# A change to a kernel

A Trainium2 kernel in raw Bass. Each change is traced through the code before it is run; then its result is given, and at the end why.

## The inputs

The reference program's inputs, by name, type and shape:

~~~text
L0_attn_x: float32 [2, 1024, 128]
L0_attn_Wq: float32 [128, 128]
L0_attn_bq: float32 [128]
L0_attn_Wk: float32 [128, 128]
L0_attn_bk: float32 [128]
L0_attn_Wv: float32 [128, 128]
L0_attn_bv: float32 [128]
L0_attn_Wo: float32 [128, 128]
L0_attn_bo: float32 [128]
L0_attn_attn_scale: float32 [1]
L0_ffn_gate_weight: float32 [32, 128]
L0_ffn_e_score_correction_bias: float32 [32]
L0_ffn_experts_gate_up: float32 [32, 128, 128]
L0_ffn_experts_down: float32 [32, 128, 64]
L0_ffn_shared_gate_w: float32 [128, 128]
L0_ffn_shared_up_w: float32 [128, 128]
L0_ffn_shared_down_w: float32 [128, 128]
~~~

## The kernel

This version passes the check below. Parts that the changes do not touch are left out, as marked.

~~~python
import concourse.bass as bass
from concourse import mybir
from concourse.alu_op_type import AluOpType as ALU
from contextlib import ExitStack
P = 128
B, T, C = 2, 1024, 128
HEADS, D = 16, 8
CHUNK = 64
E, I, TOP_K = 32, 64, 6
N_GROUP, TOPK_GROUP = 8, 4
ROUTE_SCALE = 2.5
EPS = 1e-5
BANK = 512
NTOK = B * T
NT = NTOK // P
NC = NTOK // BANK
KT = T // P
HG = 4
GPB = HEADS // HG
NG = B * GPB
STRIP = P // HG
NS = 3
NPAIR = E // 2
WIDE_G = N_GROUP + 8 - TOPK_GROUP
WIDE_E = E + 8 - TOP_K
NU = NPAIR + 1
ROWS_QK = 48
HALF_ROWS = 64
K_EXP = ROWS_QK + 3
PER_HALF = HG // 2
ONES = float.fromhex("0x1.007f000000000p+0")
PART_QT = ((3, 2, 1, 0), (6, 5, 4))
PART_KEYS = HG * KT // 2
PART_ORDER = (1, 0)
def nth_top(g, part):
    return 2 * g + PART_ORDER.index(part)
# ... lines 37 to 50 left out
def max_entries():
    entries, waiting = [], []
    for g in range(NG):
        for part in PART_ORDER:
            units = [("unit", g, part, cells, half_) for cells in max_cells(part) for half_ in range(2)]
            entries += units[0:TOP_AFTER] + waiting + units[TOP_AFTER:]
            waiting = [("top", g, part, None, None)]
    return entries + waiting
TOP_AFTER = 5
MAX_RING = 3
ENTRIES = max_entries()
NM = sum(2 * len(max_cells(part)) for part in range(2))
READS_THROUGH, TOPS_THROUGH = ([sum(e[0] == kind for e in ENTRIES[:k + 1]) for k in range(len(ENTRIES))]
                               for kind in ("unit", "top"))
FIRST_OF = {e[1]: k for k, e in reversed(list(enumerate(ENTRIES))) if e[0] == "unit"}
TOP_ENTRY = {(e[1], e[2]): k for k, e in enumerate(ENTRIES) if e[0] == "top"}
PART_STARTS = {next(k for k, e in enumerate(ENTRIES) if e[:3] == ("unit", g, part)) for g in range(NG) for part in range(2)}
LAST_OF = {(e[1], e[2]): k for k, e in enumerate(ENTRIES) if e[0] == "unit"}
def blocks():
    lower = [kt for pair in zip(range(KT - 1, KT // 2 - 1, -1), range(KT // 2 - 1, -1, -1)) for kt in pair]
    return [(kt, 1) for kt in range(KT - 1, KT // 2 - 1, -1)] + [(kt, 0) for kt in lower]
BLOCKS = blocks()
NB = len(BLOCKS)
LOWER = KT // 2
QCOLS = [P * (kt + 1) - BANK if h else min(BANK, P * (kt + 1)) for kt, h in BLOCKS]
DIAGONAL = [kt // (KT // 2) == h for kt, h in BLOCKS]
NDIAG = sum(DIAGONAL)
DIAG_BEFORE = [sum(DIAGONAL[:c]) for c in range(NB)]
SLOTS = 4
def exp_units():
    return [(c, js) for c, m in enumerate(QCOLS) for js in (((0, 1),) if 2 * m <= BANK else ((0,), (1,)))]
EXPU = exp_units()
NE = len(EXPU)
EXPS_UP_TO = [sum(u[0] <= c for u in EXPU) for c in range(NB)]
PROJ_BANK = 6
TAIL_BANKS = (6, 7, 5, 4)
RAW_SLOTS = 6
QUAD = 4
CB = 4
FIRST_TAIL = ([("out", 0, t) for t in range(QUAD)] + [("turn", 0, 0), ("proj", 0, 0)]
              + [("out", 1, t) for t in range(QUAD)] + [("turn", 1, 0), ("x1T", 0, 0), ("logit", 0, 0), ("proj", 1, 0),
                                                        ("comb", 0, 0), ("x1T", 1, 0)])
LATE_AT = {2: (0, "logit", 1, 0), 6: (1, "out", 0, 0), 7: (1, "out", 0, 1), 8: (1, "out", 0, 2), 10: (1, "out", 0, 3),
           11: (0, "comb", 1, 0), 12: (1, "turn", 0, 0), 13: (1, "proj", 0, 0), 19: (1, "x1T", 0, 0),
           20: (1, "out", 1, 0), 21: (1, "logit", 0, 0), 22: (1, "out", 1, 1), 25: (1, "out", 1, 2),
           27: (1, "out", 1, 3), 29: (1, "turn", 1, 0), 30: (1, "proj", 1, 0), 31: (1, "comb", 0, 0),
           36: (1, "x1T", 1, 0), 38: (1, "logit", 1, 0), 47: (1, "comb", 1, 0)}
NORM_AT = {15: 2, 32: 3}
ROUTER_AT = {4: 1, 23: 2, 40: 3}
SLICES = ((0,), (1, 2), (3,), (4,), (5,), (6,), (7,))
PLACE = {(0, *step): (k % 2, k // 2 + 1) for k, step in enumerate(FIRST_TAIL)}
PLACE.update({step: (2 + n % 2, n // 2 + 1) for n, step in enumerate(LATE_AT.values())})
LAST = -3e38
BIAS_BEHIND = ((0, 0), (0, 2), (1, 1), (2, 1))
POOL_RANK = {"first": 0, "split": 1, "values": 2, "bias": 2, "unit": 3, "mask": 4}
BETWEEN_MASKS = [c for c in range(LOWER, NB) if DIAGONAL[c]][:3]
def attention_order():
    ev = [(g, n) for g in range(NG) for n in range(NE)]
    mm = [(0, k) for k in range(len(ENTRIES))]
    vv = [(g, n) for g in range(NG) for n in range(NB)]
    hop, rows_latency, load = 240, 6500, 7500
    LEAD = 1.5
    t = act = dve = pool = tail_ready = 0.0
    e_done, x_done, m_done, v_done, top_done, masked = {}, {}, {}, {}, {}, {}
    copied = {(-1, 0): 0.0, (-1, 1): 0.0}
    act_todo, pe_order, act_order, masks_before = [], [], [], []
    pool_todo, pool_order, joined = [("first", 0, 0, 0.0, 750)], [], {}
    tt = [(0, n) for n in range(len(FIRST_TAIL))]
# ... lines 119 to 159 left out
    def ready_e():
        k = i["e"]
        g, n = ev[k]
        c = EXPU[n][0]
        out = max(top_done.get((g, BLOCKS[c][1]), 1e18) + rows_latency, x_done.get(ev[k - 2], 1e18) if k >= 2 else 0)
        last = NB * g + c - SLOTS
        if last >= 0:
            out = max(out, v_done.get((last // NB, last % NB), 1e18) - 300)
        return out
    def ready_m():
        k = i["m"]
        kind, g, part, _, _ = ENTRIES[k]
        if k / (NM + 2) - i["e"] / NE > LEAD and i["e"] < len(ev):
            return 1e18
        out = m_done.get(k - MAX_RING, 0)
        if kind == "top":
            out = max(out, joined.get(g, 1e18) if part == 0 else m_done[LAST_OF[g, part]] + hop)
        if g >= NS:
            out = max(out, e_done.get((g - NS, NE - 1), 1e18) + load)
        return out
    def ready_v():
        g, c = vv[i["v"]]
        out = x_done.get((g, EXPS_UP_TO[c] - 1), 1e18)
        if DIAGONAL[c]:
            out = max(out, masked.get((g, c), 1e18))
        if c == 0:
            out = max(out, copied.get((g - 1, 1), 1e18))
        elif c == LOWER:
            out = max(out, copied.get((g, 0), 1e18))
        return out
    def ready_t():
        return tail_ready if i["m"] == len(mm) else 1e18
    while any(i[k] < len(s) for k, s in streams.items()):
        run_act(t)
        run_pool(t)
        ready = [(f(), rank, k) for rank, (k, f, s) in enumerate(
            (("t", ready_t, tt), ("m", ready_m, mm), ("e", ready_e, ev), ("v", ready_v, vv))) if i[k] < len(s)]
# ... lines 197 to 211 left out
        elif k == "m":
            n = i[k]
            kind, g, part, cells, _ = ENTRIES[n]
            if kind == "unit":
                cols = sum(cell[3] for cell in cells)
                t += cols / 3.9 + 100 * sum(cell[5] for cell in cells)
                dve = max(dve, t + hop) + cols / 0.96 + 130
                m_done[n] = dve
                if n - 1 == LAST_OF.get((g - 1, 0)) or n == LAST_OF[NG - 1, 0]:
                    dve += 150
                    joined[g if n == LAST_OF[NG - 1, 0] else g - 1] = dve + hop
            else:
                t += P / 2.4 + 60
                m_done[n] = t + hop + 600
                act_todo.append(("n", g, part, t + hop, 350))
            tail_ready = dve
        elif k == "t":
            kind, q, _ = FIRST_TAIL[i[k]]
            if kind == "x1T":
                masks_before.append(sum(x_done.get((g, EXPS_UP_TO[c] - 1), 1e18) <= x1_ready - 2700
                                        for g in range(NG) for c in range(NB) if DIAGONAL[c]))
            t += {"proj": 900, "logit": 400, "comb": 250}.get(kind, 250)
            tail_ready = t + lag[kind]
            if kind == "proj" and q == 0:
                x1_ready = t + 6200
            elif kind == "logit":
                routed = t + 9000
            elif kind == "comb":
                x1_ready = routed + 5500
            what, q, _ = FIRST_TAIL[i[k] + 1] if i[k] + 1 < len(FIRST_TAIL) else ("", 0, 0)
            if what == "x1T":
                tail_ready = max(tail_ready, x1_ready)
            elif what == "comb":
                tail_ready = max(tail_ready, routed)
            if kind in ("turn", "x1T", "logit", "comb"):
                act_todo.append(("t", 0, i[k], t + hop, 500))
        else:
            g, c = vv[i[k]]
            t += 4 * QCOLS[c] / 2.4 + 80
            v_done[g, c] = t
            if c == LOWER - 1:
                act_todo.append(("c", g, 0, t + hop, 590))
            elif c == NB - 1:
                act_todo.append(("c", g, 1, t + hop, 590))
        pe_order.append((k, *streams[k][i[k]]))
        i[k] += 1
    run_act(1e18)
    run_pool(1e18)
    return pe_order, act_order, pool_order, masks_before, t
def build(nc, a, out):
    f32, bf16, f32r = mybir.dt.float32, mybir.dt.bfloat16, mybir.dt.float32r
    ACT, AX = mybir.ActivationFunctionType, mybir.AxisListType
    ctx = ExitStack()
    with ctx:
        def sb(name, shape, dt):
            return ctx.enter_context(nc.sbuf_tensor(name, shape, dt))
        def sem(name):
            return ctx.enter_context(nc.semaphore(name))
        ident = sb("ident", [P, P], f32)
        ident_of = [sb(f"ident_of_{n}", [P, P], bf16) for n in range(2)]
        mask_of = [sb(f"mask_of_{n}", [P, P], bf16) for n in range(2)]
# ... lines 273 to 293 left out
        stats = sb("stats", [P, NT, 6], f32)
        mv = sb("mv", [P, NT, 2], f32)
        ve, half, rstd = (sb(n, [P, NT], f32) for n in ("ve", "half", "rstd"))
        csum, cs2 = sb("csum", [P, KT], f32), sb("cs2", [P, KT], f32)
        with ExitStack() as early:
            def first(name, shape, dt):
                return early.enter_context(nc.sbuf_tensor(name, shape, dt))
# ... lines 301 to 306 left out
        moT = sb("moT", [P, 2, BANK], f32)
        sg, au, hh = (rows[:, slot, :].bitcast(f32).rearrange("p (s t) -> p s t", t=BANK)
                      for rows, slot in ((rows_q, 2), (rows_k, 2), (rows_q, 0)))
        yy = sb("yy", [P, 2, QUAD, C], f32)
# ... lines 311 to 316 left out
        def piece_of(n):
            at[0] += n
            return work[:, at[0] - n:at[0]]
        sc, sfc, comb, ex = (piece_of(KT * E) for _ in range(4))
# ... lines 321 to 325 left out
        ps = ctx.enter_context(nc.psum_tensor("ps", [P, 8 * BANK], f32))
        def bank(n, cols=BANK, at=0):
            return ps[:, n * BANK + at:n * BANK + at + cols]
        wq_loaded = sem("wq_loaded")
        proj_loaded = sem("proj_loaded")
        xT_loaded = [sem(f"xT_loaded_{n}") for n in range(NC)]
        wv_loaded = sem("wv_loaded")
# ... lines 333 to 342 left out
        parts_ready = sem("parts_ready")
# ... lines 344 to 348 left out
        rows_loaded = [sem(f"rows_loaded_{n}") for n in range(NS)]
# ... lines 350 to 359 left out
        exps_ready = sem("exps_ready")
# ... lines 361 to 370 left out
        stats_ready = sem("stats_ready")
        moments_ready = sem("moments_ready")
        var_ready = sem("var_ready")
        rstd_ready = sem("rstd_ready")
        x1_normed = sem("x1_normed")
# ... lines 376 to 382 left out
        gates_ready, ups_ready = sem("gates_ready"), sem("ups_ready")
# ... lines 384 to 388 left out
        sum_copied = sem("sum_copied")
        sum_by_token = sem("sum_by_token")
        y_summed = sem("y_summed")
        y_ready = sem("y_ready")
        squares_masked = sem("squares_masked")
        out_stored = [sem("out_stored_0"), sem("out_stored_1")]
        tail_read = [sem(f"tail_read_{n}") for n in TAIL_BANKS]
        scr = a["scratch"]
        def pairs(i):
            return i - (i + NU - 1) // NU
        def wait_read(eng, i):
            if i % NU:
                eng.wait_ge(gated_ready, pairs(i + 1))
            else:
                eng.wait_ge(hidden_ready, i + 1)
        MAX_BANK = 5
        VALUES = 4
        def max_bank(k):
            return MAX_BANK + k % MAX_RING
        def maxima_of(plane):
            of = mx[:, plane * PART_KEYS:(plane + 1) * PART_KEYS]
            return of, of.rearrange("p (j q) -> p j q", q=KT // 2)
        def wait_max_bank(pe, k):
            if ENTRIES[k][0] == "unit":
                pe.wait_ge(max_read, READS_THROUGH[k])
            else:
                pe.wait_ge(tops_copied, TOPS_THROUGH[k])
        ACC, BACK = 6, 7
        BACK_AT = {48: 0, 53: 1, 58: 2}
        SUM_AT = {at + 2: n for at, n in BACK_AT.items()}
        STORE_AT = {at + 9: n for at, n in SUM_AT.items() if n < NC - 2}
        ROOTS = ((2, 2 * QUAD), (3, 3 * QUAD), *((4 + n, QUAD * n) for n in range(NC)))
        def place(step):
            which, count = PLACE[step]
            return tail_read[which], count, bank(TAIL_BANKS[which])
        def wait_step(eng, step):
            read, count, _ = place(step)
            eng.wait_ge(read, count)
        def load_row_tensor(eng, g, which):
            b, r = g // GPB, slice((g % GPB) * STRIP, (g % GPB + 1) * STRIP)
            s, dst = g % NS, (rows_q, rows_k)[which]
            for half_ in range(2):
# ... lines 431 to 438 left out
                for row, n, src in spans:
                    eng.dma_start(dst[at + row:at + row + n, s, :], src).then_inc(rows_loaded[s], 16)
        ROWS_ALL = 12 * 16
        MAX_ROWS_ALL = 2 * 16
# ... lines 443 to 445 left out
        def _(sp):
            def load_chunk(n):
                sp.dma_start(xT[:, n * BANK:(n + 1) * BANK],
                             a["xT"][:, n * BANK:(n + 1) * BANK]).then_inc(xT_loaded[n], 16)
# ... lines 450 to 454 left out
            sp.dma_start(bk[:, :], a["bk"]).then_inc(proj_loaded, 16)
            sp.dma_start(wv[:, :], a["wvT"]).then_inc(wv_loaded, 16)
            for n in range(1, NC):
                load_chunk(n)
# ... lines 459 to 462 left out
            sp.dma_start(bvr[:, :], a["bv"].to_broadcast([P, C])).then_inc(v_consts_loaded, 16)
            sp.dma_start(ident[:, :], a["ident"]).then_inc(v_consts_loaded, 16)
            def load_rows(g):
                if g == GPB:
                    sp.wait_ge(parts_stored[1], 16 * NC)
                load_row_tensor(sp, g, 0)
                load_row_tensor(sp, g, 1)
            def store_parts(n):
                q_or_k, n4 = n % 2, n // 2
                sp.wait_ge(parts_ready, n + 1)
                half_batch = slice((n4 % 2) * BANK, (n4 % 2 + 1) * BANK)
                sp.dma_start(scr[q_or_k, n4 // 2][:, :, half_batch].rearrange("h c t -> c h t"),
                             parts[:, n, :, :]).then_inc(parts_stored[n4 // 2], 16)
            for n in range(NC):
                store_parts(n)
            sp.wait_ge(parts_stored[0], 16 * NC)
            sp.wait_ge(slot0_cleared, 2)
            load_row_tensor(sp, 0, 0)
            sp.wait_ge(rows_loaded[0], ROWS_ALL)
            for n in range(NC, 2 * NC):
                store_parts(n)
# ... lines 484 to 490 left out
            def load_unit(u):
                if u >= RAW_SLOTS:
                    sp.wait_ge(unit_split_steps, 2 * (u - RAW_SLOTS + 1))
                sp.dma_start(w_raw[:, u % RAW_SLOTS, :],
                             a["unitT"][:, u, 0:2 * P]).then_inc(unit_loaded[u % RAW_SLOTS], 16)
# ... lines 496 to 508 left out
            def store_output(n):
                sp.wait_ge(y_ready, QUAD * (n + 1))
                sp.dma_start(out[n * BANK:(n + 1) * BANK, :].rearrange("(t p) c -> p t c", p=P),
                             yy[:, n % 2, :, :]).then_inc(out_stored[n % 2], 16)
            u = 0
            for g in range(NG):
# ... lines 515 to 520 left out
                if 1 <= g <= NG - NS:
                    sp.wait_ge(exp_scores, NE * g)
                    load_rows(g + NS - 1)
                for _ in range(3):
                    if u < NU:
                        load_unit(u)
                        u += 1
            sp.wait_ge(exp_scores, NE * (NG - 2))
            for n in range(NC):
                sp.wait_ge(comb_stored[n], 16)
# ... lines 531 to 543 left out
            for s in range(2):
                sp.wait_ge(out_stored[s], 16 * NC // 2)
        @block.gpsimd
        def _(pool):
# ... lines 548 to 556 left out
            def values(g):
                pool.wait_ge(v_consts_loaded, 16 * 2)
                pool.wait_ge(v_ready, 2 * (g // GPB + 1))
                if g >= 2:
                    pool.wait_ge(values_used, NB * (g - 1))
                c0 = (g % GPB) * STRIP
                src = V[:, (g // GPB) * KT:(g // GPB + 1) * KT, c0:c0 + STRIP]
                bias = bvr[:, c0:c0 + STRIP].rearrange("p (j d) -> p j d", d=D)
                pool.tensor_tensor(Vg[:, g % 2, :, :, 0:D], src.rearrange("p k (j d) -> p k j d", d=D),
                                   bias.unsqueeze(1).to_broadcast([P, KT, HG, D]), ALU.add).then_inc(values_ready, 1)
                pool.wait_ge(values_ready, g + 1)
            def mask(g, c):
                pool.wait_ge(exps_ready, NE * g + EXPS_UP_TO[c])
                at = QCOLS[c] - P
                v = probs[:, c % SLOTS, :, :]
# ... lines 572 to 580 left out
            def split_unit(u):
                pool.wait_ge(unit_loaded[u % RAW_SLOTS], 16 * (u // RAW_SLOTS + 1))
                pool.tensor_copy(w_hi[:, u, :], w_raw[:, u % RAW_SLOTS, :]).then_inc(unit_split_steps, 1)
                pool.wait_ge(unit_split_steps, 2 * u + 1)
                pool.tensor_tensor(w_lo[:, u, :], w_raw[:, u % RAW_SLOTS, :], w_hi[:, u, :],
                                   ALU.subtract).then_inc(unit_split_steps, 1)
                pool.wait_ge(unit_split_steps, 2 * u + 2)
            def root(n, at, k):
                pool.wait_ge(var_ready, n + 1)
                pool.tensor_tensor(rstd[:, at:at + k], ve[:, at:at + k], half[:, at:at + k],
                                   ALU.pow).then_inc(rstd_ready, 1)
                pool.wait_ge(rstd_ready, n + 1)
            def split_top(g, part):
                if g >= 1:
# ... lines 595 to 598 left out
                pool.wait_ge(max_split_steps, n + 1)
                pool.tensor_tensor(mr[:, part, :], top, mh[:, part, 0, :], ALU.subtract).then_inc(max_split_steps, 1)
                pool.wait_ge(max_split_steps, n + 2)
                pool.tensor_copy(mh[:, part, 1, :], mr[:, part, :]).then_inc(max_split_steps, 1)
                pool.wait_ge(max_split_steps, n + 3)
                pool.tensor_tensor(mh[:, part, 2, :], mr[:, part, :], mh[:, part, 1, :],
                                   ALU.subtract).then_inc(max_split, 1)
            def begin():
                values(0)
            def bias(n):
                pool.wait_ge(tail_consts_loaded, 16 * 5)
                quad = x[:, QUAD * n:QUAD * (n + 1), :]
                pool.tensor_tensor(quad, quad, bob[:, :].unsqueeze(1).to_broadcast([P, QUAD, C]),
                                   ALU.add).then_inc(x_biased, 1)
                pool.wait_ge(x_biased, n + 1)
# ... lines 614 to 634 left out
        def _(act):
# ... lines 636 to 638 left out
            for n in range(2 * NC):
                act.wait_ge(proj_done, n + 1)
                if n >= 2:
                    act.wait_ge(parts_ready, n - 1)
                how = dict(scale=scale[:, 0:1], bias=bqs[:, 0:1]) if n % 2 == 0 else dict(bias=bk[:, 0:1])
                act.activation(q32[:, n % 2, :], bank(PROJ_BANK + n % 2), ACT.Identity, **how).then_inc(proj_copied, 1)
                act.activation(parts[:, n, 0, :], bank(PROJ_BANK + n % 2), ACT.Identity, **how).then_inc(proj_copied, 1)
            act.wait_ge(parts_stored[0], 16 * NC)
            act.wait_ge(slot0_cleared, 2)
            load_row_tensor(act, 0, 1)
            for n in range(NC):
                act.wait_ge(v_projected, n + 1)
                act.copy(V[:, 4 * n:4 * n + 4, :], bank(n).rearrange("p (t c) -> p t c", c=C)).then_inc(v_ready, 1)
            def exponentials(g, n):
                c, js = EXPU[n]
                cols, per = QCOLS[c], len(js)
                act.wait_ge(exp_scores, NE * g + n + 1)
                if NB * g + c >= SLOTS:
                    act.wait_ge(values_used, NB * g + c - SLOTS + 1)
# ... lines 658 to 661 left out
                else:
                    src, dst = src[:, :, 0:cols], dst[:, :, js[0], :]
                act.activation(dst, src, ACT.Exp).then_inc(exps_ready, 1)
            def copy_top(g, part):
                k = TOP_ENTRY[g, part]
                if g >= 1:
                    act.wait_ge(max_split, nth_top(g, part) - 1)
                act.wait_ge(tops_ready, nth_top(g, part) + 1)
                act.activation(mn[:, part, :], bank(max_bank(k), P)[0:PART_KEYS, :], ACT.Copy,
                               scale=-1.0).then_inc(tops_copied, 1)
            def copy_output(g, second):
                h = 0 if second else 1
                act.wait_ge(values_used, NB * g + (NB if second else LOWER))
                act.copy(oT[:, g, h * BANK:(h + 1) * BANK], bank(VALUES)).then_inc(output_copied[h], 1)
            def tail_step(step):
                b, kind, q, _ = step
                n, (o, count, src) = 2 * b + q, place(step)
                if kind == "turn":
                    act.wait_ge(out_by_channel, n + 1)
                    act.copy(attT[:, :], src).then_inc(o, 1)
                elif kind == "x1T":
                    act.wait_ge(x1_by_channel, n + 1)
                    if n == 0:
                        act.wait_ge(values_ready, NG)
                    act.copy(x1hi[:, n * BANK:(n + 1) * BANK], src).then_inc(x1_high, 1)
                elif kind == "logit":
                    act.wait_ge(logits_ready, n + 1)
                    if b:
                        act.wait_ge(comb_ready, q + 1)
                    act.activation(ex[:, q * QUAD * E:(q + 1) * QUAD * E], src[:, 0:QUAD * E], ACT.Exp,
                                   scale=-1.0).then_inc(o, 1)
                elif kind == "comb":
                    act.wait_ge(comb_by_expert, n + 1)
                    cols = slice(n * BANK, (n + 1) * BANK)
                    act.copy(combT[:, cols], src[0:E, :]).then_inc(o, 1)
                    act.wait_ge(o, count)
                    act.dma_start(a["weights"][:, cols], combT[:, cols]).then_inc(comb_stored[n], 16)
            def gate(i):
                act.wait_ge(gates_ready, i + 1)
                if i >= 2:
                    wait_read(act, i - 2)
                act.activation(sg[:, i % 2, :], bank(i % 2), ACT.Silu).then_inc(silu_ready, 1)
            for kind, g, n in act_order:
                if kind == "x":
# ... lines 706 to 715 left out
            def expert_sum(n):
                act.wait_ge(down_done, NU * (n + 1))
                if n >= 2:
                    act.wait_ge(sum_by_token, n - 1)
                act.copy(moT[:, n % 2, :], bank(ACC)).then_inc(sum_copied, 1)
            for i in range(NC * NU + 1):
                if i >= NU and i % NU == 2:
# ... lines 723 to 729 left out
        def _(dve):
            for at in (HALF_ROWS // 2, 3 * HALF_ROWS // 2):
                dve.memset(rows_k[at:at + HALF_ROWS // 2, 0, :].bitcast(f32), ONES).then_inc(slot0_cleared, 1)
            for n in range(2 * NC):
                s = n % 2
                dve.wait_ge(proj_copied, 2 * n + 2)
                dve.tensor_tensor(r32[:, s, :], q32[:, s, :], parts[:, n, 0, :], ALU.subtract).then_inc(split_steps, 1)
                dve.wait_ge(split_steps, 2 * n + 1)
                dve.tensor_copy(parts[:, n, 1, :], r32[:, s, :]).then_inc(split_steps, 1)
                dve.wait_ge(split_steps, 2 * n + 2)
                dve.tensor_tensor(parts[:, n, 2, :], r32[:, s, :], parts[:, n, 1, :],
                                  ALU.subtract).then_inc(parts_ready, 1)
            def reduce(k):
                _, g, part, cells, half_ = ENTRIES[k]
# ... lines 744 to 753 left out
                else:
                    dst = maxima_of(part if first else 2)[1][:, j:j + per, qt % (KT // 2)]
                dve.tensor_reduce(dst, src, AX.X, ALU.max).then_inc(max_read, 1)
                if k - 1 == LAST_OF.get((g - 1, 0)) or k == LAST_OF[NG - 1, 0]:
                    dve.wait_ge(max_read, READS_THROUGH[k if k == LAST_OF[NG - 1, 0] else k - 1])
                    dve.tensor_tensor(maxima_of(0)[0], maxima_of(0)[0], maxima_of(2)[0],
                                      ALU.max).then_inc(max_joined, 1)
# ... lines 761 to 765 left out
            dve.wait_ge(gate_split, 1)
            dve.tensor_tensor(gate_lo[:, :], gate_w[:, :], gate_hi[:, :], ALU.subtract).then_inc(gate_split, 1)
            dve.wait_ge(x_biased, NC)
            steps = [0]
            def steps_before(n):
                steps[0] += n
                return steps[0] - n
            def output(step):
                b, _, q, i = step
                t, (done, _, src) = KT * b + QUAD * q + i, place(step)
                o = src.rearrange("p (h e) -> p h e", e=STRIP)
                dve.wait_ge(out_by_token, t + 1)
                dve.reciprocal(rec[:, t % 2, :], o[:, :, D]).then_inc(sums_inverted, 1)
                dve.wait_ge(sums_inverted, t + 1)
                if i == 0 and t:
                    dve.wait_ge(out_by_channel, 2 * b + q)
                if t == 0:
                    dve.wait_ge(v_ready, NC)
                dve.tensor_tensor(att[:, i * C:(i + 1) * C].rearrange("p (h d) -> p h d", d=D), o[:, :, 0:D],
                                  rec[:, t % 2, :].unsqueeze(2).to_broadcast([P, HEADS, D]),
                                  ALU.mult).then_inc(done, 1)
            def residual(step):
                n, (done, _, src) = 2 * step[0] + step[2], place(step)
                dve.wait_ge(projected, n + 1)
                quad = x[:, QUAD * n:QUAD * (n + 1), :]
                dve.tensor_tensor(quad, src.rearrange("p (t c) -> p t c", c=C), quad, ALU.add).then_inc(done, 1)
            def statistics(step):
                n = 2 * step[0] + step[2]
                wait_step(dve, step)
                for t in range(QUAD * n, QUAD * (n + 1)):
                    dve.bn_stats(stats[:, t, :], x[:, t, :]).then_inc(stats_ready, 1)
            def aggregate(n, before):
                dve.wait_ge(stats_ready, before + QUAD)
                for t in range(QUAD * n, QUAD * (n + 1)):
                    dve.bn_aggr(mv[:, t, :], stats[:, t, :]).then_inc(moments_ready, 1)
                dve.wait_ge(moments_ready, before + QUAD)
                quad = slice(QUAD * n, QUAD * (n + 1))
                dve.tensor_scalar(ve[:, quad], mv[:, quad, 1], EPS, None, ALU.add).then_inc(var_ready, 1)
            def first_norm(n, before):
                dve.wait_ge(rstd_ready, before + 1)
                for t in range(QUAD * n, QUAD * (n + 1)):
                    dve.tensor_scalar(x[:, t, :], x[:, t, :], mv[:, t, 0:1], rstd[:, t:t + 1],
                                      ALU.subtract, ALU.mult).then_inc(x1_normed, 1)
            def x1_low(step):
                n, (done, _, src) = 2 * step[0] + step[2], place(step)
                dve.wait_ge(x1_high, n + 1)
                cols = slice(n * BANK, (n + 1) * BANK)
                dve.tensor_tensor(x1lo[:, cols], src, x1hi[:, cols], ALU.subtract).then_inc(done, 1)
            sc3, sfc3 = (v.rearrange("p (t e) -> p t e", e=E) for v in (sc, sfc))
            per = E // N_GROUP
            def router(chunk, n):
# ... lines 817 to 841 left out
                elif n == 3:
# ... lines 843 to 851 left out
                    dve.tensor_tensor(msk[:, tiles, 0:E].rearrange("p t (g e) -> p t g e", e=per),
                                      sfc[:, flat].rearrange("p (t g e) -> p t g e", e=per, g=N_GROUP),
                                      keep[:, tiles, :].unsqueeze(3).to_broadcast([P, per_tile, N_GROUP, per]),
                                      ALU.mult).then_inc(router_steps, 1)
                elif n == 4:
                    dve.wait_ge(router_steps, steps_before(per_tile))
# ... lines 858 to 865 left out
                elif n == 6:
# ... lines 867 to 870 left out
                    dve.wait_ge(router_steps, steps_before(1))
                    dve.tensor_tensor(comb[:, flat], comb[:, flat], sc[:, flat], ALU.mult).then_inc(router_steps, 1)
                elif n == 7:
                    dve.wait_ge(router_steps, steps_before(1))
# ... lines 875 to 880 left out
                    dve.scalar_tensor_tensor(comb3[:, tiles, :], comb3[:, tiles, :], ROUTE_SCALE,
                                             cs2[:, tiles].unsqueeze(2).to_broadcast([P, per_tile, E]),
                                             ALU.mult, ALU.mult).then_inc(comb_ready, 1)
            def late(at):
                step = LATE_AT.get(at - 1)
                if step is not None and step[1] == "out":
                    output(step)
                elif step is not None and step[1] == "proj":
                    residual(step)
                elif step is not None and step[1] == "x1T":
                    x1_low(step)
                for first_at, n in NORM_AT.items():
                    if at == first_at:
                        statistics((n // 2, "proj", n % 2, 0))
                    elif at == first_at + 1:
                        aggregate(n, QUAD * n)
                    elif at == first_at + 3:
                        first_norm(n, n)
                for first_at, n in ROUTER_AT.items():
                    if 0 <= at - first_at < len(SLICES):
                        for part in SLICES[at - first_at]:
                            router(n, part)
            for q in range(2):
                if q == 0:
                    for t in range(QUAD):
                        output((0, "out", 0, t))
                residual((0, "proj", q, 0))
                statistics((0, "proj", q, 0))
                aggregate(q, QUAD * q)
                if q == 0:
                    for t in range(QUAD):
                        output((0, "out", 1, t))
                first_norm(q, q)
                x1_low((0, "x1T", q, 0))
                if q == 0:
                    for part in range(8):
                        router(0, part)
            def second_sum(n):
                dve.wait_ge(sum_by_token, n + 1)
                if n >= 2:
                    dve.wait_ge(out_stored[n % 2], 16 * (n // 2))
                dve.tensor_tensor(yy[:, n % 2, :, :], bank(BACK).rearrange("p (t c) -> p t c", c=C),
                                  x[:, QUAD * n:QUAD * (n + 1), :], ALU.add).then_inc(y_summed, 1)
            def second_norm(n, step):
                if step == 0:
                    second_sum(n)
                elif step == 1:
                    dve.wait_ge(y_summed, n + 1)
                    for t in range(QUAD * n, QUAD * (n + 1)):
                        dve.bn_stats(stats[:, t, :], yy[:, n % 2, t % QUAD, :]).then_inc(stats_ready, 1)
                elif step == 2:
                    aggregate(n, QUAD * (4 + n))
                else:
                    dve.wait_ge(rstd_ready, (4 + n) + 1)
                    for t in range(QUAD * n, QUAD * (n + 1)):
                        y = yy[:, n % 2, t % QUAD, :]
                        dve.tensor_scalar(y, y, mv[:, t, 0:1], rstd[:, t:t + 1], ALU.subtract,
                                          ALU.mult).then_inc(y_ready, 1)
            for i in range(NC * NU):
                n, u = i // NU, i % NU
                late(i)
                for first_at, m in SUM_AT.items():
                    if i - first_at in (0, 1, 2, 4):
                        second_norm(m, i - first_at)
                dve.wait_ge(silu_ready, i + 1)
                dve.wait_ge(ups_ready, i + 1)
                if i >= 2:
                    dve.wait_ge(down_done, i - 1)
                if u:
                    dve.tensor_tensor(au[:, i % 2, :], bank(2 + i % 2), sg[:, i % 2, :],
                                      ALU.mult).then_inc(gated_ready, 1)
                    dve.wait_ge(gated_ready, pairs(i + 1))
                    p = NPAIR * n + u - 1
                    dve.wait_ge(comb_rows_loaded[p % CB], 32 * (p // CB + 1))
                    dve.tensor_tensor(hh[:, i % 2, :], comb_rows[:, p % CB, :], au[:, i % 2, :],
                                      ALU.mult).then_inc(hidden_ready, 1)
                else:
                    dve.tensor_tensor(hh[:, i % 2, :], bank(2 + i % 2), sg[:, i % 2, :],
                                      ALU.mult).then_inc(hidden_ready, 1)
            for step in (0, 1, 2, 4):
                second_norm(NC - 1, step)
        @block.tensor
        def _(pe):
            def project_values(t):
                n = t // QUAD
                mm = pe.matmul(bank(n, P, t % QUAD * P), xT[:, t * P:(t + 1) * P], wv[:, :], start=True, stop=True)
                if t % QUAD == QUAD - 1:
                    mm.then_inc(v_projected, 1)
            pe.wait_ge(wq_loaded, 16)
            for n in range(2 * NC):
                if n == 1:
                    pe.wait_ge(proj_loaded, 64)
                if n % 2 == 0:
                    pe.wait_ge(xT_loaded[n // 2], 16)
                if n >= 2:
                    pe.wait_ge(proj_copied, 2 * (n - 1))
                n4 = n // 2
                pe.matmul(bank(PROJ_BANK + n % 2), (wq, wk)[n % 2][:, :], xT[:, n4 * BANK:(n4 + 1) * BANK],
                          start=True, stop=True).then_inc(proj_done, 1)
                if n == 1:
                    pe.wait_ge(wv_loaded, 16)
                if n >= 1:
                    project_values(2 * n - 2)
                    project_values(2 * n - 1)
            project_values(NT - 2)
            project_values(NT - 1)
            def max_entry(k):
                kind, g, part, cells, half_ = ENTRIES[k]
                s = g % NS
                if k >= MAX_RING:
                    wait_max_bank(pe, k - MAX_RING)
                if kind == "top":
                    if g == 0:
                        pe.wait_ge(v_consts_loaded, 16 * 2)
                    if part == 0:
                        pe.wait_ge(max_joined, g + 1)
                    else:
                        pe.wait_ge(max_read, READS_THROUGH[LAST_OF[g, part]])
                    pe.transpose(bank(max_bank(k), P)[0:PART_KEYS, :], maxima_of(part)[0],
                                 ident[:, :]).then_inc(tops_ready, 1)
                    return
                if k == FIRST_OF[g]:
                    pe.wait_ge(rows_loaded[s], ROWS_ALL * (g // NS + 1))
                    if g == 0:
                        pe.wait_ge(mask_consts_loaded, 16 * 4)
                        pe.wait_ge(proj_copied, 4 * NC)
                r0 = half_ * HALF_ROWS
                for j, qt, k0, m, at, first in cells:
                    q = rows_q[r0:r0 + ROWS_QK, s, j * T + qt * P:j * T + (qt + 1) * P]
                    mm = pe.matmul(bank(max_bank(k), m, at), q,
                                   rows_k[r0:r0 + ROWS_QK, s, j * T + k0:j * T + k0 + m],
                                   start=True, stop=not first, tile_position=(r0, 0))
                    for piece, cols in ((0, CHUNK), (1, P)) if first else ():
                        mm = pe.matmul(bank(max_bank(k), cols, at), ident_of[piece][r0:r0 + HALF_ROWS, :],
                                       mask_of[piece][r0:r0 + HALF_ROWS, 0:cols], start=False, stop=piece == 1,
                                       tile_position=(r0, 0))
                mm.then_inc(max_scores, 1)
            def exp_unit(g, n):
                s = g % NS
# ... lines 1020 to 1025 left out
                if NE * g + n >= 2:
                    pe.wait_ge(exps_ready, NE * g + n - 1)
                for a_, j in enumerate(js):
                    for half_ in range(2):
                        r = slice(half_ * HALF_ROWS, half_ * HALF_ROWS + K_EXP)
                        q0 = j * T + upper * BANK
                        mm = pe.matmul(bank((n % 2) * 2 + half_, cols, a_ * cols),
                                       rows_k[r, s, j * T + kt * P:j * T + (kt + 1) * P],
                                       rows_q[r, s, q0:q0 + cols],
                                       start=True, stop=True, tile_position=(half_ * HALF_ROWS, 0))
                mm.then_inc(exp_scores, 1)
            def values(g, c):
                (kt, upper), cols = BLOCKS[c], QCOLS[c]
                if c == 0:
                    pe.wait_ge(values_ready, g + 1)
                    if g >= 1:
                        pe.wait_ge(output_copied[0], g)
                elif c == LOWER:
                    pe.wait_ge(output_copied[1], g + 1)
                pe.wait_ge(exps_ready, NE * g + EXPS_UP_TO[c])
                if DIAGONAL[c]:
                    pe.wait_ge(squares_masked, 2 * (NDIAG * g + DIAG_BEFORE[c] + 1))
                for j in range(HG):
                    mm = pe.matmul(bank(VALUES, cols)[STRIP * j:STRIP * (j + 1), :],
                                   Vg[:, g % 2, kt, j, :], probs[:, c % SLOTS, j, 0:cols],
                                   start=c in (0, LOWER), stop=c in (LOWER - 1, NB - 1),
                                   tile_position=(0, STRIP * j), skip_group_check=True)
                mm.then_inc(values_used, 1)
            def tail_step(step):
                b, kind, q, i = step
                n, (done, count, dst) = 2 * b + q, place(step)
                if count > 1:
                    pe.wait_ge(done, count - 1)
                elif b == 0 and kind == "out":
                    pe.wait_ge(max_read, NM * NG)
                    pe.wait_ge(tops_copied, 2 * NG)
                else:
                    pe.wait_ge(output_copied[0], NG)
                if kind == "out":
                    if q == 0 and i == 0:
                        for h in range(2):
                            pe.wait_ge(output_copied[h], GPB * (b + 1))
                    t = QUAD * q + i
                    for g in range(GPB):
                        mm = pe.transpose(dst[:, g * P:(g + 1) * P], oT[:, b * GPB + g, t * P:(t + 1) * P],
                                          ident[:, :])
                    mm.then_inc(out_by_token, 1)
                elif kind == "turn":
                    wait_step(pe, (b, "out", q, QUAD - 1))
                    wait_step(pe, (b, "out", q, QUAD - 2))
                    for t in range(QUAD):
                        mm = pe.transpose(dst[:, t * P:(t + 1) * P], att[:, t * C:(t + 1) * C], ident[:, :])
                    mm.then_inc(out_by_channel, 1)
                elif kind == "proj":
                    wait_step(pe, (b, "turn", q, 0))
                    for t in range(QUAD):
                        mm = pe.matmul(dst[:, t * P:(t + 1) * P], attT[:, t * P:(t + 1) * P], wo[:, :],
                                       start=True, stop=True)
                    mm.then_inc(projected, 1)
                elif kind == "x1T":
                    pe.wait_ge(x1_normed, QUAD * (n + 1))
                    for t in range(QUAD):
                        mm = pe.transpose(dst[:, t * P:(t + 1) * P], x[:, QUAD * n + t, :], ident[:, :])
                    mm.then_inc(x1_by_channel, 1)
                elif kind == "logit":
                    wait_step(pe, (b, "x1T", q, 0))
                    pe.wait_ge(gate_split, 2)
                    for t in range(QUAD):
                        cols = slice((QUAD * n + t) * P, (QUAD * n + t + 1) * P)
                        o = dst[:, t * E:(t + 1) * E]
                        pe.matmul(o, x1hi[:, cols], gate_hi[:, :], start=True, stop=False)
                        pe.matmul(o, x1hi[:, cols], gate_lo[:, :], start=False, stop=False)
                        mm = pe.matmul(o, x1lo[:, cols], gate_hi[:, :], start=False, stop=True)
                    mm.then_inc(logits_ready, 1)
                else:
                    pe.wait_ge(comb_ready, n + 1)
                    for t in range(QUAD):
                        mm = pe.transpose(dst[0:E, t * P:(t + 1) * P], comb3[:, QUAD * q + t, :], ident[:, :])
                    mm.then_inc(comb_by_expert, 1)
            def up(i):
                n, u = i // NU, i % NU
                cols = slice(n * BANK, (n + 1) * BANK)
                for half_, dst, ready in ((0, bank(i % 2), gates_ready), (1, bank(2 + i % 2), ups_ready)):
                    if i >= 2 and half_ == 0:
                        pe.wait_ge(silu_ready, i - 1)
                    if i >= 2 and half_ == 1:
                        wait_read(pe, i - 2)
                    w = slice(half_ * P, (half_ + 1) * P)
                    pe.matmul(dst, w_hi[:, u, w], x1hi[:, cols], start=True, stop=False)
                    pe.matmul(dst, w_hi[:, u, w], x1lo[:, cols], start=False, stop=False)
                    pe.matmul(dst, w_lo[:, u, w], x1hi[:, cols], start=False, stop=True).then_inc(ready, 1)
            for kind, g, n in pe_order:
                if kind == "e":
                    exp_unit(g, n)
                elif kind == "m":
                    max_entry(n)
                elif kind == "v":
                    i = n - (NB - 3)
                    if g == NG - 1 and i in (0, 1):
                        if i == 0:
                            pe.wait_ge(unit_split_steps, 2 * NU)
                            pe.wait_ge(exps_ready, NE * NG)
                        up(i)
                    values(g, n)
                else:
                    tail_step((0, *FIRST_TAIL[n]))
            def down(i):
                n, u = i // NU, i % NU
                if i == 0:
                    pe.wait_ge(downs_loaded, 16)
                    wait_step(pe, (0, "comb", 0, 0))
                pe.wait_ge(hidden_ready, i + 1)
                if u == 0 and n >= 1:
                    pe.wait_ge(sum_copied, n)
                pe.matmul(bank(ACC), w_down[:, u, :], hh[:, i % 2, :], start=u == 0,
                          stop=u == NU - 1).then_inc(down_done, 1)
            def back(n):
                pe.wait_ge(sum_copied, n + 1)
                if n == 0:
                    wait_step(pe, (0, "x1T", 1, 0))
                else:
                    pe.wait_ge(y_summed, n)
                for t in range(QUAD):
                    mm = pe.transpose(bank(BACK, P, t * P), moT[:, n % 2, t * P:(t + 1) * P], ident[:, :])
                mm.then_inc(sum_by_token, 1)
            for h in range(2):
                pe.wait_ge(output_copied[h], NG)
            for i in range(NC * NU + 2):
                if 2 <= i < NC * NU:
                    up(i)
                if i in BACK_AT:
                    back(BACK_AT[i])
                if i >= 2:
                    down(i - 2)
                if i in LATE_AT:
                    tail_step(LATE_AT[i])
            back(NC - 1)
def kernel(**inputs):
    import numpy as np
    import ml_dtypes
    import concourse.bacc as bacc
    from concourse import mybir as mb
    from concourse.bass_utils import run_bass_kernel_spmd as run
    v = {k: np.asarray(a) for k, a in inputs.items()}
    def by_depth(w):
        return w.reshape(GPB, HG, D, -1).transpose(0, 2, 1, 3).reshape(C, -1)
    gate_up = v["L0_ffn_experts_gate_up"].reshape(NPAIR, 2, 2, I, C).transpose(4, 0, 2, 1, 3).reshape(C, NPAIR, 2 * P)
    shared = np.concatenate([v["L0_ffn_shared_gate_w"].T, v["L0_ffn_shared_up_w"].T], 1)[:, None, :]
    down = v["L0_ffn_experts_down"].reshape(NPAIR, 2, C, I).transpose(1, 3, 0, 2).reshape(P, NPAIR, C)
    tokens = v["L0_attn_x"].reshape(NTOK, C)
    at = np.arange(P)
    qb, kb = (at // CHUNK * CHUNK)[:, None], (at // CHUNK * CHUNK)[None, :]
    masked = (qb >= kb) & (at[None, :] - at[:, None] - 2 * (kb - qb) >= 1)
    mask = np.where(masked, np.float32(-3e38), np.float32(0)).astype(ml_dtypes.bfloat16)
    arrays = {
        "x": tokens, "xT": tokens.T,
        "wqT": by_depth(v["L0_attn_Wq"]).T, "wkT": by_depth(v["L0_attn_Wk"]).T,
        "wvT": v["L0_attn_Wv"].T, "woT": v["L0_attn_Wo"].T,
        "bq": by_depth(v["L0_attn_bq"]), "bk": by_depth(v["L0_attn_bk"]),
        "bv": v["L0_attn_bv"][None], "bo": v["L0_attn_bo"][None],
        "attn_scale": v["L0_attn_attn_scale"][None],
        "gateT": v["L0_ffn_gate_weight"].T, "ebias": v["L0_ffn_e_score_correction_bias"][None],
        "unitT": np.concatenate([np.concatenate([shared, gate_up], 1),
                                 np.concatenate([v["L0_ffn_shared_down_w"].T[:, None, :], down], 1)], 2),
        "ident": np.eye(P, dtype=np.float32), "ident_bf16": np.eye(P, dtype=ml_dtypes.bfloat16),
        "mask_qk": mask,
    }
    nc = bacc.Bacc("TRN2", target_bir_lowering=False, num_devices=1)
    feeds, a = {}, {}
    for name, array in arrays.items():
        array = np.ascontiguousarray(array)
        feeds[f"in_{name}"] = array
        a[name] = nc.dram_tensor(f"in_{name}", array.shape, mb.dt.from_np(array.dtype), kind="ExternalInput").ap()
    a["scratch"] = nc.dram_tensor("scratch", (2, B, 3, C, T), mb.dt.bfloat16).ap()
    a["weights"] = nc.dram_tensor("weights", (E, NTOK), mb.dt.float32).ap()
    out = nc.dram_tensor("out", (NTOK, C), mb.dt.float32, kind="ExternalOutput").ap()
    build(nc, a, out)
    r = run(nc, [feeds], core_ids=[0])
    return r.results[0]["out"].reshape(B, T, C)
~~~

## The check

Each version is built for the chip and then run in the instruction-level simulator with its race detector on. The run must end, and the outputs must be finite and agree with the reference within bounds. A version can fail by a data race, a semaphore race, a deadlock, NaN or inf, wrong values, a read of memory that it has not written, or a refusal by the build. The simulator fills memory that was never written with NaN and refuses most reads of bytes that still belong to an earlier tile. The race detector takes semaphore waits and drains, with what follows from them, as order. Queue order serves between TensorE's matmuls and transposes, except in the row-tile case below; on another engine it does not order a compute instruction's write after an earlier compute instruction's read, whatever the distance. It also counts as data races, when nothing orders them, two engines on one PSUM bank and 32-partition quadrant, reads included; two matmuls from different row tiles of one tiling mode into one bank and quadrant; and two Pool instructions in which different Q7 cores both read or both write the same 16 partitions, the cores being counted from each operand's start partition. A wait on an engine's compute instruction covers its earlier compute instructions. Most reads of SBUF or PSUM bytes last written under another tensor's name are refused, padding included.

## Change 1, to the kernel above

~~~diff
--- before.py
+++ after.py
@@ -83,6 +83,7 @@
 NE = len(EXPU)
 EXPS_UP_TO = [sum(u[0] <= c for u in EXPU) for c in range(NB)]
 PROJ_BANK = 6
+VALUES_AT_PARTS, VALUES_AT_ROWS = {4: 6, 7: 7, 10: 8}, 13
 TAIL_BANKS = (6, 7, 5, 4)
 RAW_SLOTS = 6
 QUAD = 4
@@ -244,7 +245,7 @@
             elif what == "comb":
                 tail_ready = max(tail_ready, routed)
             if kind in ("turn", "x1T", "logit", "comb"):
-                act_todo.append(("t", 0, i[k], t + hop, 500))
+                act_todo.append(("t", 0, i[k], t + hop + (1500 if kind == "comb" else 0), 500))
         else:
             g, c = vv[i[k]]
             t += 4 * QCOLS[c] / 2.4 + 80
@@ -911,8 +912,8 @@
                     for t in range(QUAD):
                         output((0, "out", 1, t))
                 first_norm(q, q)
-                x1_low((0, "x1T", q, 0))
                 if q == 0:
+                    x1_low((0, "x1T", 0, 0))
                     for part in range(8):
                         router(0, part)
             def second_sum(n):
@@ -957,8 +958,17 @@
                 else:
                     dve.tensor_tensor(hh[:, i % 2, :], bank(2 + i % 2), sg[:, i % 2, :],
                                       ALU.mult).then_inc(hidden_ready, 1)
-            for step in (0, 1, 2, 4):
-                second_norm(NC - 1, step)
+                if i == 1:
+                    x1_low((0, "x1T", 1, 0))
+            dve.wait_ge(sum_by_token, NC)
+            for t in range(QUAD):
+                dve.bn_stats(stats[:, NT - QUAD + t, :], bank(BACK, P, t * P)).then_inc(stats_ready, 1)
+            aggregate(NC - 1, QUAD * (4 + NC - 1))
+            dve.wait_ge(out_stored[(NC - 1) % 2], 16 * ((NC - 1) // 2))
+            dve.wait_ge(rstd_ready, 4 + NC)
+            for t in range(NT - QUAD, NT):
+                dve.tensor_scalar(yy[:, (NC - 1) % 2, t % QUAD, :], bank(BACK, P, t % QUAD * P), mv[:, t, 0:1],
+                                  rstd[:, t:t + 1], ALU.subtract, ALU.mult).then_inc(y_ready, 1)
         @block.tensor
         def _(pe):
             def project_values(t):
@@ -977,13 +987,13 @@
                 n4 = n // 2
                 pe.matmul(bank(PROJ_BANK + n % 2), (wq, wk)[n % 2][:, :], xT[:, n4 * BANK:(n4 + 1) * BANK],
                           start=True, stop=True).then_inc(proj_done, 1)
-                if n == 1:
-                    pe.wait_ge(wv_loaded, 16)
-                if n >= 1:
-                    project_values(2 * n - 2)
-                    project_values(2 * n - 1)
-            project_values(NT - 2)
-            project_values(NT - 1)
+            pe.wait_ge(wv_loaded, 16)
+            for t in range(NT):
+                if t in VALUES_AT_PARTS:
+                    pe.wait_ge(parts_ready, VALUES_AT_PARTS[t])
+                if t == VALUES_AT_ROWS:
+                    pe.wait_ge(rows_loaded[0], ROWS_ALL // 3)
+                project_values(t)
             def max_entry(k):
                 kind, g, part, cells, half_ = ENTRIES[k]
                 s = g % NS
@@ -1102,10 +1112,11 @@
                     for t in range(QUAD):
                         mm = pe.transpose(dst[0:E, t * P:(t + 1) * P], comb3[:, QUAD * q + t, :], ident[:, :])
                     mm.then_inc(comb_by_expert, 1)
-            def up(i):
+            def up(i, halves=(0, 1)):
                 n, u = i // NU, i % NU
                 cols = slice(n * BANK, (n + 1) * BANK)
-                for half_, dst, ready in ((0, bank(i % 2), gates_ready), (1, bank(2 + i % 2), ups_ready)):
+                for half_ in halves:
+                    dst, ready = ((bank(i % 2), gates_ready), (bank(2 + i % 2), ups_ready))[half_]
                     if i >= 2 and half_ == 0:
                         pe.wait_ge(silu_ready, i - 1)
                     if i >= 2 and half_ == 1:
@@ -1124,8 +1135,11 @@
                     if g == NG - 1 and i in (0, 1):
                         if i == 0:
                             pe.wait_ge(unit_split_steps, 2 * NU)
+                            pe.wait_ge(exps_ready, NE * NG - 1)
+                            up(0, (0,))
+                            up(1, (0,))
                             pe.wait_ge(exps_ready, NE * NG)
-                        up(i)
+                        up(i, (1,))
                     values(g, n)
                 else:
                     tail_step((0, *FIRST_TAIL[n]))
@@ -1148,6 +1162,17 @@
                 for t in range(QUAD):
                     mm = pe.transpose(bank(BACK, P, t * P), moT[:, n % 2, t * P:(t + 1) * P], ident[:, :])
                 mm.then_inc(sum_by_token, 1)
+            def residual_first():
+                pe.wait_ge(y_summed, NC - 1)
+                pe.wait_ge(x1_normed, NT)
+                pe.matmul(bank(BACK), ident[:, :], x[:, NT - QUAD:NT, :].rearrange("p t c -> p (t c)"),
+                          start=True, stop=True)
+            def add_sum():
+                pe.wait_ge(sum_copied, NC)
+                for t in range(QUAD):
+                    mm = pe.matmul(bank(BACK, P, t * P), moT[:, (NC - 1) % 2, t * P:(t + 1) * P], ident[:, :],
+                                   start=False, stop=True, skip_group_check=True)
+                mm.then_inc(sum_by_token, 1)
             for h in range(2):
                 pe.wait_ge(output_copied[h], NG)
             for i in range(NC * NU + 2):
@@ -1155,11 +1180,13 @@
                     up(i)
                 if i in BACK_AT:
                     back(BACK_AT[i])
+                if i == NC * NU:
+                    residual_first()
                 if i >= 2:
                     down(i - 2)
                 if i in LATE_AT:
                     tail_step(LATE_AT[i])
-            back(NC - 1)
+            add_sum()
 def kernel(**inputs):
     import numpy as np
     import ml_dtypes
~~~

### Trace

1. Hunks in order.
 - New constants `VALUES_AT_PARTS = {4: 6, 7: 7, 10: 8}` and `VALUES_AT_ROWS = 13`.
 - The order model delays "comb" on ACT by 1500, which can alter `act_order`.
 - DVE: `x1_low` of quad 1 moves from before the expert loop to after `i == 1` (bank 7, `x1lo`, `tail_read[1]`).
 - DVE tail: the last `second_norm` becomes `bn_stats` and `tensor_scalar` straight from bank 7.
 - PE: the value projections (banks 0-3) move behind all eight q/k projections, with waits on `parts_ready` and `rows_loaded[0]`.
 - PE: `up` gains `halves`; gate halves 0 and 1 go before the last exponential wait.
 - PE: `residual_first` and `add_sum` replace `back(3)` (bank 7, `sum_by_token`).

2. Constants: NC=4, NT=16, GPB=4, NG=8, NU=17, NC*NU=68. `QCOLS` is 512,384,256,128 for the upper blocks, then 512,512,512,384,512,256,512,128. `EXPU` has 6+14 entries, so NE=20.

3. Moved projections. The loop n=0..7 uses banks 6 and 7, with `proj_copied >= 2*(n-1)` from n=2. The value matmuls then write banks 0..3, four per bank, with `v_projected` at t=3,7,11,15. Does any `parts_ready` wait close a cycle? DVE raises it to 8 from `proj_copied` alone, and ACT supplies all 16 of those before its first `v_projected` wait. No cycle. `wv_loaded` is waited for before t=0, and all four `xT_loaded` waits precede it.

4. The wait at t=13: `pe.wait_ge(rows_loaded[0], ROWS_ALL // 3)`. `ROWS_ALL` is 12*16=192, so the target is 64. Liveness: SP issues `load_row_tensor(sp, 0, 0)` after `parts_stored[0] >= 64`, and ACT issues `load_row_tensor(act, 0, 1)` after the same wait and before it waits on `v_projected`. Neither depends on t=13, so the wait ends.

5. Which increments meet 64? Each loading transfer does `.then_inc(rows_loaded[s], 16)`. The spans are partly left out, but the total of 192 is fixed by the full waits in `max_entry` and on SP. SP issues one tensor's transfers and ACT the other's, into one semaphore. No printed wait separates the two groups: both are released by `parts_stored[0]` and `slot0_cleared`. By the Trainium skill's DMA page, engines post their +1 separately, completion is not FIFO per issuing engine, and transfers in flight on one semaphore fill each other's count. So 64 can be reached by SP transfers, ACT transfers or fractions of several.

6. Could an unseen line serialise them? The issue points lie on two engines, and `load_row_tensor` is called alike for each. The printed part shows a plain loop of `dma_start` with increments, and `half_` runs twice over the spans. Even if one side were serialised inside, the other side's increments could still supply part of 64. Printed waits elsewhere on several transfers take the whole sum (`parts_stored[0]` 64, `proj_loaded` 64, `comb_rows_loaded` 32 per use), and chunks of xT have a semaphore each. This wait is different: it is met by differing increments. No data is consumed on it, since `max_entry` later waits for 192, so it is no data race; the ambiguous wait itself remains.

7. Early gates. `exps_ready >= 159` covers unit n=18 of group 7, in banks (18%2)*2 = 0 and 1. Unit 19 uses banks 2 and 3. `up(0,(0,))` and `up(1,(0,))` write banks 0 and 1 only; the up halves write 2 and 3 after 160. `silu_ready` waits apply only for i>=2. `sg` lies in `rows_q` slot 2, whose last group is 5, and `gates_ready` follows all scores on PE. This place is clean.

8. Late `x1_low`. Step (0,"x1T",1,0) is k=15: bank 7, count 8. Its consumers are PE's logit at i=2, through `wait_step`, and `back(0)` at i=48. DVE i=0 and i=1 need `silu_ready` 2, `ups_ready` 2 and the first comb rows; PE issued both ups before, and comb is k=14. PE reaches the logit after `up(2)` and `down(0)`, which need `silu_ready` 1 and `hidden_ready` 1. DVE then finishes i=1 and raises the count. `up` for chunk 1 begins at i=17, behind the logit wait. The cycle question closes there.

9. `residual_first` at i=68: `y_summed >= 3` comes from `second_sum(2)` at DVE i=60, fed by `back(2)` at PE i=58. `x1_normed` totals 16 after the norm at i=35. The fp32 identity matmul writes all 512 columns of bank 7 with start=True. `down(66)` and `down(67)` use bank 6, so they leave bank 7's bits alone. `add_sum` computes moT.T @ ident with start=False onto set bits, which adds as the Trainium skill's PSUM page describes. `sum_by_token` reaches 4.

10. DVE tail counts: `stats_ready` 16+12+4=32 against 28+4; `moments_ready` is the same; `var_ready` 8 feeds root n=7, and `rstd_ready` 8 equals 4+NC. Is rewriting `mv` of quad 3 ordered after `first_norm` read it? `x1_normed` 16 goes to PE, and `sum_by_token` 4 returns to DVE, so yes. `yy` slot 1 waits on `out_stored[1] >= 16`; `y_ready` reaches 16 for the last store. No remaining waiter needs `y_summed` 4.

11. ACT's new order depends on `run_act`, which is left out; the printed lines show no cycle from the 1500 shift.

12. Weighing: the arithmetic, bank use and counters of the tail close. The place that stays open is the partial wait of 64 on a semaphore that transfers from two queues raise concurrently to 192. It is met early, during projection, on every schedule. The forecast is a semaphore race at t=13, with some doubt because the wait serves only for timing and guards no bytes.

Verdict before the run: it fails with a semaphore race (chance of passing: 35 in 100).

### Result

The version failed with a semaphore race.

~~~text
SemaphoreRace: PE (I-3617) waits for semaphore $135 rows_loaded_0 >= 64, which can be met by SP (I-78) (incremented it to 16), SP (I-79) (incremented it to 32), Activation (I-1171) (incremented it to 48), SP (I-80) (incremented it to 64) and also by Activation (I-1173) (incremented it to 112), SP (I-82) (incremented it to 128), Activation (I-1174) (incremented it to 144), SP (I-83) (incremented it to 160): on hardware the wait may pass after either.
~~~

## Trying a fix

Step 5 found it: `pe.wait_ge(rows_loaded[0], ROWS_ALL // 3)` asks for 64 of 192. The message meets it with three SP increments and Activation's I-1171, or also with increments up to 160 from both queues. Only the full count of 192 names a definite set.

~~~diff
--- before.py
+++ after.py
@@ -993,5 +993,5 @@
                     pe.wait_ge(parts_ready, VALUES_AT_PARTS[t])
                 if t == VALUES_AT_ROWS:
-                    pe.wait_ge(rows_loaded[0], ROWS_ALL // 3)
+                    pe.wait_ge(rows_loaded[0], ROWS_ALL)
                 project_values(t)
             def max_entry(k):
~~~

At 192 every group 0 transfer is counted, and group 3's reuse of the semaphore follows `exp_scores`, hence this wait. SP and ACT both issue their loads before anything needs `v_projected`, so no cycle shows. The `parts_ready` waits count single ordered DVE increments. The risk is a second fault hidden by the first, in `act_order` or in left-out lines that reuse early memory such as `xT`; the printed tail counts agree. Chance of passing: 87 in 100.

The patched version passed the check.

The pass confirms that counting all 192 removes the race and that the longer wait closes no cycle in the simulator; the patched version was not run on a chip. The patch cures the fault. It gives up the early release: `project_values(13)` to `project_values(15)` now stand behind every transfer of group 0's rows. A semaphore of its own for the transfers meant to pace the projections, with the waits for `ROWS_ALL` adjusted to it, could keep a release before the last one; that was not tried.

## Why change 1 failed

A wait for a count on a semaphore that several DMAs in flight raise is definite only if every increment that it does not count is ordered after the wait or after the increments that it counts. The checker applies this rule, and the Trainium skill's DMA page gives the hardware side: completion is not FIFO per issuing engine. Before the change the printed waits on `rows_loaded[0]`, in `max_entry` and on SP, took the full sum.

On a chip the wait could pass at varying times, but it guards no bytes: the value matmuls read `xT` and `wv`, and the row readers stand behind the wait for 192. By the printed code only the checker objects.

The trace in hindsight. The forecast before the run was right. Steps 4 to 6 decided it, and they hold. The message settles the doubt over the left-out lines of `load_row_tensor`: increments of both engines can meet the wait.

Step 11 rested on the left-out `run_act`. The pass of the patched version shows no fault in the hunks of steps 7 to 11 in the simulator, and tests none of them alone.

To carry over. When a wait is added as a pacing point on a semaphore that several DMAs raise, from one queue or from more, check that every increment it does not count is ordered after the wait or after the increments that it counts. Where the DMAs are in flight together with no such order, a partial value can be met by different transfers, and the check objects even if the wait guards no data.
